# A change to a kernel

A Trainium2 kernel in Tile for eight cores. Each change is traced through the code before it is run; then its result is given, and at the end why.

## The inputs

From the reference program:

~~~python
kernel_name = 'mk_adj_resnorm_d2_adj_r2_7e97f9'
_drawn_inputs = setup_float32
def setup_float32(seed: int=0):
    np.random.seed(seed)
    _w = jnp.asarray
    def _rec_inputs():
        import jax
        import jax.numpy as jnp
        _gk = jax.random.key(0)
        x = -0.000929 + 1 * jax.random.normal(jax.random.fold_in(_gk, 1), (8192, 64), jnp.float32)
        _w = (1.0 + jnp.arange(8192, dtype=jnp.float32)) ** (-0.5)
        _w = _w / _w.mean()
        _pij = jnp.clip(0.000244141 * _w[:, None] * _w[None, :], 0.0, 1.0)
        _a = jax.random.uniform(jax.random.fold_in(_gk, 2), (8192, 8192)) < _pij
        _af = _a.astype(jnp.float32)
        adj = _af
        return (x, adj)
    x, adj = _rec_inputs()
    def _L0_gnn_setup():
        import jax, jax.numpy as jnp
        import numpy as np
        N, D_IN, D_OUT = (8192, 64, 64)
        AVG_DEG = 32.0
        L2_EPS = 1e-12
        key = jax.random.key(0)
        kx, ka, kw, kb = jax.random.split(key, 4)
        X = jax.random.normal(kx, (N, D_IN), dtype=jnp.float32)
        adj = (jax.random.uniform(ka, (N, N)) < AVG_DEG / N).astype(jnp.float32)
        bound = 1.0 / np.sqrt(2 * D_IN)
        W = jax.random.uniform(kw, (2 * D_IN, D_OUT), dtype=jnp.float32, minval=-bound, maxval=bound)
        b = jax.random.uniform(kb, (D_OUT,), dtype=jnp.float32, minval=-bound, maxval=bound)
        return {'X': X, 'adj': adj, 'W': W, 'b': b}
    _L0_gnn_all = _L0_gnn_setup()
    _L0_gnn_in = {k: v for k, v in _L0_gnn_all.items() if k in ('W', 'b')}
    del _L0_gnn_all
    def _L1_gnn_setup():
        import jax, jax.numpy as jnp
        import numpy as np
        HOP = 2
        N = 8192
        HIDDEN = 64
        key = jax.random.key(0)
        k1, k2, k3 = jax.random.split(key, 3)
        user_embs = jax.random.normal(k1, (N, HIDDEN), dtype=jnp.float32)
        adj = jax.random.uniform(k2, (N, N), dtype=jnp.float32)
        limit = float(np.sqrt(6.0 / (2 * HIDDEN + HIDDEN)))
        W = jax.random.uniform(k3, (HOP, 2 * HIDDEN, HIDDEN), dtype=jnp.float32, minval=-limit, maxval=limit)
        return {'user_embs': user_embs, 'adj': adj, 'W': W}
    _L1_gnn_all = _L1_gnn_setup()
    _L1_gnn_in = {k: v for k, v in _L1_gnn_all.items() if k in ('W',)}
    del _L1_gnn_all
    return {'x': x, 'adj': adj, 'L0_gnn_W': _L0_gnn_in['W'], 'L0_gnn_b': _L0_gnn_in['b'], 'L1_gnn_W': _L1_gnn_in['W']}
def setup_float32(seed=0):
    import zlib
    import numpy as np
    out = dict(_drawn_inputs(seed))
    spreads = {}
    factors = {}
    for name, (base, spread) in spreads.items():
        noise = np.random.default_rng([zlib.crc32(name.encode()), seed]).standard_normal(out[name].shape)
        drawn = base * np.exp(spread * noise) if base else spread * noise
        out[name] = jnp.asarray(drawn.astype(out[name].dtype))
    for name, factor in factors.items():
        out[name] = (out[name] * factor).astype(out[name].dtype)
    return out
def setup_inputs():
    return {k: jnp.asarray(v).astype(jnp.bfloat16) for k, v in setup_float32(0).items()}
~~~

## The kernel

This version passes the check below.

~~~python
from concourse import mybir
import concourse.bass as bass
from concourse.masks import make_identity
F32 = mybir.dt.float32
BF = mybir.dt.bfloat16
I32 = mybir.dt.int32
ACT = mybir.ActivationFunctionType
OP = mybir.AluOpType
R = 8
D = 64
KT = 64
ROWS = [128, 256, 256, 256, 128]
C = len(ROWS)
BASE = [sum(ROWS[:c]) for c in range(C)]
GROUPS = [(c, h) for c in range(C) for h in range(ROWS[c] // 64)]
TILE, SLOT, _pair = [], [], []
for c in range(C):
    if ROWS[c] == 256:
        TILE.append(len(set(TILE)))
        SLOT.append([0, 1])
    elif _pair:
        TILE.append(_pair.pop())
        SLOT.append([1])
    else:
        TILE.append(len(set(TILE)))
        SLOT.append([0])
        _pair.append(TILE[-1])
BANK, _used = [], [0, 0]
for c in range(C):
    b = min((0, 1), key=lambda b: (_used[b], b))
    BANK.append((b, _used[b]))
    _used[b] += ROWS[c]
def column(q):
    c = next(c for c in range(C) if TILE[c] == q // 2 and q % 2 in SLOT[c])
    return (BASE[c] + q % 2, 2) if ROWS[c] == 256 else (BASE[c], 1)
ORDER = """
K36 XT K20 XTe T0.0 DV0.0 DA0.0 ED0.0 EA0.0 T0.1 K70 DV0.1 DA0.1 DP0 ED0.1 EA0.1 M0.0 W M0.1 T1.0 DV1.0 DA1.0 PZ EA1.0
ED1.0 T1.1 PZe DA1.1 DP1 DV1.1 M1.0 EA1.1 ED1.1 T2.0 M1.1 ED2.0 EA2.0 DA2.0 DV2.0 T2.1 DV2.1 AE0 DP2 ED2.1
EA2.1 Z0 M2.0 DA2.1 DG0 T3.0 M2.1 A0 EA3.0 T3.1 DA3.0 ED3.0 DV3.1 M3.0 ED3.1 PA0 EA3.1 T4.0 DV3.0 DA3.1 DP3
B0 M3.1 ED4.0 EA4.0 T4.1 DV4.0 DA4.1 M4.0 ED4.1 PB0 EA4.1 T5.0 DV4.1 N0 DA4.0 M4.1 S0 ED5.0 DV5.0 T5.1 EA5.0
DP5 DV5.1 DA5.0 M5.0 ED5.1 EA5.1 T6.0 DA5.1 M5.1 ED6.0 H0.0.1 H0.0.0 H0.0.3 DV6.0 EA6.0 H0.1.3 H0.1.2 H0.1.1
DG1 H0.0.2 T6.1 AE1 DA6.0 DP6 Z1 M6.0 ED6.1 EA6.1 H0.1.0 T7.0 A1 DA6.1 M6.1 ED7.0 PA1 EA7.0 H0.2.0 T7.1
DV6.1 DA7.0 DP7 B1 M7.0 EA7.1 ED7.1 T8.0 PB1 DA7.1 DV7.0 N1 M7.1 EA8.0 ED8.0 H0.2.1 DA8.0 T8.1 DV8.0 S1 DP8
M8.0 DV8.1 EA8.1 ED8.1 DA8.1 T9.0 DV7.1 M8.1 EA9.0 ED9.0 H0.2.2 DA9.0 T9.1 DV9.0 DP9 DA9.1 M9.0 DV9.1 EA9.1
H1.1.1 ED9.1 H1.2.0 H1.2.2 H1.0.3 M9.1 T10.0 DG2 AE2 H0.2.3 DA10.0 Z2 H1.0.2 EA10.0 T10.1 ED10.0 DP10 DA10.1
H1.0.0 A2 M10.0 EA10.1 H1.1.0 ED10.1 H1.2.3 H1.0.1 H1.1.2 DV10.0 T11.0 DA11.0 DV11.0 M10.1 DV10.1 EA11.0
H1.3.0 ED11.0 PA2 DA11.1 H0.3.0 T11.1 DV11.1 DP11 B2 T12.0 EA11.1 M11.0 EA12.0 ED11.1 H1.1.3 DA12.0 H1.2.1
ED12.0 T12.1 DV12.0 DA12.1 M11.1 ED12.1 T13.0 EA12.1 DV12.1 M12.0 ED13.0 EA13.0 H0.3.2 DA13.0 M12.1 PB2
DV13.0 T13.1 DV13.1 DP12 M13.0 DA13.1 ED13.1 T14.0 DV14.0 EA13.1 H1.3.2 ED14.0 H1.3.1 EA14.0 N2 H0.3.1 M13.1
DG3 DA14.0 T14.1 DP14 H0.4.0 AE3 DV14.1 H0.3.3 EA14.1 H1.3.3 Z3 ED14.1 DA14.1 M14.0 S2 A3 T15.0 DA15.0 M14.1
ED15.0 PA3 T15.1 EA15.0 DV15.1 DP15 H2.3.2 DA15.1 B3 M15.0 H2.2.0 EA15.1 H2.4.0 ED15.1 PB3 H2.0.2 H2.3.3
H2.1.1 DV15.0 H0.4.1 N3 M15.1 DG4 H2.4.3 H1.4.3 AE4 H2.1.2 H2.2.2 S3 Z4 H2.3.1 A4 H2.2.1 H1.4.1 H2.0.1
H2.0.0 H0.4.2 H2.1.0 PA4 H2.2.3 B4 H0.4.3 H2.3.0 H2.0.3 H3.2.0 H3.4.0 H3.2.2 PB4 TT H3.0.0 N4 H3.3.0 H3.0.1
H3.4.1 S4 H3.2.3 XU H3.4.3 H3.1.2 XUe H3.0.2 H3.0.3 H3.1.1 H3.2.1 H3.1.3 H4.1.1 H4.0.3 H4.3.0 H4.1.2 H4.2.2
H4.4.1 H4.0.2 H4.2.3 H4.0.0 H4.3.3 H4.1.3 H4.3.2 H4.3.1 H4.0.1 H4.4.2 H4.2.1 H3.3.1 FE0 H4.1.0 FZ0 H4.2.0
H4.4.3 H2.1.3 FT0 FE2 FS0 H3.1.0 H3.3.2 FE1 H1.4.0 H4.4.0 H2.4.1 H3.4.2 FZ1 H3.3.3 FT1 H2.4.2 H1.4.2 FE3 FS1
FZ2 FE4 G0.1 FT2 FS2 G0.4 FZ3 G0.2 FT3 FS3 G0.3 FZ4 FT4 FS4 G0.0
""".split()
SPLIT = [
    (704, 832), (384, 896), (896, 128), (1280, 256), (1088, 960), (960, 832), (1024, 256), (832, 960),
    (896, 640), (576, 960), (384, 640), (704, 320), (960, 576), (1280, 768), (896, 640), (1024, 768),
]
def input_shard_spec():
    shard = ("core_a", "core_b", "hbm")
    return {"adj": (shard, None), "x": (shard, None)}
def kernel(tc, ins, outs):
    nc = tc.nc
    adj, x, out = ins["adj"], ins["x"], outs[0]
    W0, b0, W1 = ins["L0_gnn_W"], ins["L0_gnn_b"], ins["L1_gnn_W"]
    with (
        tc.sbuf_pool(name="big", bufs=1) as big,
        tc.sbuf_pool(name="stage", bufs=4) as stage,
        tc.sbuf_pool(name="wk", bufs=2) as wk,
        tc.psum_pool(name="ps", bufs=1) as ps,
    ):
        xo = big.tile([128, 4, 2, D], BF, name="xo")
        for t in range(4):
            if t > 0 and all(ROWS[TILE.index(k)] == 256 for k in (t - 1, t)):
                continue
            cs = [c for c in range(C) if TILE[c] == t]
            c = cs[0]
            if ROWS[c] == 128:
                step = (BASE[cs[1]] - BASE[c]) // 128
                src = x[:, :].rearrange("(s p) d -> p s d", p=128)[:, BASE[c] // 128 : BASE[c] // 128 + step + 1 : step]
                nc.sync.dma_start(out=xo[:, t], in_=src)
            else:
                n = next((k for k in range(t, 4) if ROWS[TILE.index(k)] == 128), 4) - t
                src = x[BASE[c] : BASE[c] + 256 * n, :].rearrange("(c p s) d -> p c (s d)", c=n, s=2)
                nc.sync.dma_start(out=xo[:, t : t + n], in_=src)
        blank = big.tile([128, 64], BF, name="blank")
        nc.vector.memset(blank[:], 0.0)
        ident = big.tile([128, 128], BF, name="ident")
        make_identity(nc, ident[:])
        nhalf = big.tile([128, 2], F32, name="nhalf")
        nc.vector.memset(nhalf[:], -0.5)
        def chunked(flat):
            v = flat.rearrange("p (t f) -> p t f", t=4)
            return [
                v[:, TILE[c], 512 * SLOT[c][0] : 512 * SLOT[c][-1] + 512]
                .rearrange("p (r f) -> p r f", r=R)
                for c in range(C)
            ]
        x0 = big.tile([128, R, 8 * D], BF, name="x0")
        x1b_ = big.tile([128, R * 8 * D], BF, name="x1r")
        x1r = chunked(x1b_[:])
        x2r = chunked(x0[:].rearrange("p r f -> p (r f)"))
        outr = []
        for c in range(C):
            p0, f0 = 64 * (TILE[c] % 2) + 32 * SLOT[c][0], 2048 * (TILE[c] // 2)
            outr.append(x1b_[p0 : p0 + ROWS[c] // 4, f0 : f0 + 2048].rearrange("p (r h f) -> p r h f", r=R, f=D * len(SLOT[c])))
        AT = [big.tile([128, KT, ROWS[c]], BF, name=f"AT{c}") for c in range(C)]
        wst = big.tile([128, 6, D], BF, name="wst")
        bias = big.tile([128, D], BF, name="bias")
        wpad = big.tile([128, 2, 6, D], BF, name="wpad")
        nc.gpsimd.memset(wpad[:], 0.0)
        warm = big.tile([128, 2], F32, name="warm")
        eps = big.tile([128, 1], F32, name="eps")
        nc.vector.memset(eps[:], 1e-5)
        nc.scalar.activation(out=warm[:], in_=eps[:].broadcast_to([128, 2]), func=ACT.Sqrt)
        def load_weights(layer):
            n = slice(0, 2) if layer == 0 else slice(2, 6)
            for h in range(2):
                src = W0[:, :].rearrange("(n p) d -> p n d", n=2) if layer == 0 else \
                    W1[:, :, :].rearrange("k (n p) d -> p (k n) d", n=2)
                ins = nc.sync.dma_start(out=wst[64 * h : 64 * h + 64, n, :], in_=src)
                if layer == 1:
                    after(ins.ins, loads[-1])
            if layer == 0:
                nc.sync.dma_start(out=bias[:], in_=b0[:].partition_broadcast(128))
        def weights(layer):
            w = slice(0, 2) if layer == 0 else slice(2, 6)
            for h in range(2):
                nc.vector.tensor_copy(out=wpad[64 * h : 64 * h + 64, h, w], in_=wst[64 * h : 64 * h + 64, w])
        w0t, w0b, w0a = wpad[:, :, 0], wpad[:, :, 1], wst[:, 1]
        w1a, w1x = [wst[:, 2], wst[:, 4]], [wpad[:, :, 3], wpad[:, :, 5]]
        groups = [list(range(8))]
        FINISH = [0, 1, 2, 3, 4]
        with tc.collective(
            replica_groups=groups,
            shared_outs=[x0[:], x1b_[:]],
            sems=1 + 3 * C,
        ) as cc:
            sems = list(cc.sems)
            def share(dst, src, repeat="R p f -> S p R f", **sizes):
                s = sems.pop(0)
                n = cc.remote_dma_broadcast_einops(dst, src, remote_sem=s, repeat=repeat, sizes=sizes)
                cc.wait_inc(s, n, acquire=[dst])
            share(x0[:], xo[:].rearrange("p c s d -> p (c s d)"))
            def transposed_pe(srcs):
                t = ps.tile([128, len(srcs), 128], BF, name="tp", tag="epi")
                for k, src in enumerate(srcs):
                    for s in range(2):
                        nc.tensor.transpose(t[64 * s : 64 * s + 64, k, :], src[:, 64 * s : 64 * s + 64], ident[:])
                return t
            def transposed_out(t, nm):
                o = big.tile([128, 4, 128], BF, name=nm)
                nc.vector.tensor_copy(out=o[:], in_=t[:])
                return [o[:, k, :] for k in range(4)]
            def rows(zp, terms):
                for i in range(zp.shape[1]):
                    for k, (lhsT, rhs) in enumerate(terms(i)):
                        for h in range(2):
                            nc.tensor.matmul(
                                zp[64 * h : 64 * h + 64, i, :], lhsT=lhsT[:, 64 * h : 64 * h + 64], rhs=rhs,
                                start=k == 0, stop=k == len(terms(i)) - 1, skip_group_check=True,
                            )
            def own(t4, c):
                return t4[:, TILE[c], SLOT[c][0] : SLOT[c][-1] + 1]
            x1f = big.tile([128, 4, 2, D], F32, name="x1f")
            x1b, x2b, ob = (big.tile([128, 4, 2, D], BF, name=n) for n in ("x1b", "x2b", "ob"))
            def prelude_pe():
                zp = ps.tile([128, 8, D], F32, name="zp", tag="epi")
                rows(zp[:], lambda i: [(xT[i // 2], w0t[:, i % 2, :])])
                return zp
            def prelude_out(zp):
                z = big.tile([128, 4, 2, D], F32, name="z0")
                nc.vector.tensor_tensor(
                    out=z[:].rearrange("p c s d -> p (c s) d"), in0=zp[:],
                    in1=bias[:].unsqueeze(1).broadcast_to([128, 8, D]), op=OP.add,
                )
                return z
            def work(name, c, *shape):
                return wk.tile([128, 2, *shape], F32, name=name)[:, 0 : len(SLOT[c])]
            def kept(name, c, *shape):
                return big.tile([128, 2, *shape], F32, name=f"{name}{c}")[:, 0 : len(SLOT[c])]
            def moments(c, v, keep):
                st, mv, rs = work("st", c, 6), keep("mv", c, 2), keep("rs", c)
                n = len(SLOT[c])
                for s in range(n):
                    nc.vector.bn_stats(out=st[:, s, :], in_=v[:, s, :])
                for s in range(n):
                    nc.vector.bn_aggr(out=mv[:, s, :], in_=st[:, s, :])
                return mv, rs
            def power(t):
                nc.gpsimd.tensor_tensor(out=t, in0=t, in1=nhalf[:, 0 : t.shape[1]], op=OP.pow)
            def normalise(eng, dst, v, mv, rs):
                for s in range(dst.shape[1]):
                    eng.tensor_scalar(
                        out=dst[:, s, :], in0=v[:, s, :], scalar1=mv[:, s, 0:1], scalar2=rs[:, s : s + 1],
                        op0=OP.subtract, op1=OP.mult,
                    )
            dg = [big.tile([128, len(SLOT[c])], F32, name=f"dg{c}") for c in range(C)]
            def evict0(agg, c):
                aT = wk.tile([128, 256], BF, name="aT")[:, 0 : ROWS[c]]
                nc.scalar.copy(out=aT, in_=agg)
                return aT
            def zed(c, aT, xT, wx, wa):
                zp = ps.tile([128, 2, D], F32, name="zq", tag="epi")[:, 0 : len(SLOT[c])]
                rows(zp, lambda i: [(xT[TILE[c]], wx[:, SLOT[c][i], :]), (aT[:, 128 * i : 128 * i + 128], wa)])
                return zp
            def epi_a(c, zp):
                n = len(SLOT[c])
                z, rl, sq, ss = work("z", c, D), work("rl", c, D), work("sq", c, D), work("ss", c)
                for s in range(n):
                    nc.vector.scalar_tensor_tensor(
                        out=z[:, s, :], in0=zp[:, s, :], scalar=dg[c][:, s : s + 1], in1=own(z0, c)[:, s, :],
                        op0=OP.mult, op1=OP.add,
                    )
                for s in range(n):
                    nc.vector.scalar_tensor_tensor(
                        out=sq[:, s, :], in0=z[:, s, :], scalar=0.0, in1=z[:, s, :], op0=OP.max, op1=OP.mult,
                        accum_out=ss[:, s : s + 1],
                    )
                if c < C - 1:
                    nc.vector.tensor_scalar(out=ss, in0=ss, scalar1=1e-24, scalar2=None, op0=OP.max)
                return z, rl, ss
            def epi_a_root(c, z, rl, ss):
                if c < C - 1:
                    power(ss)
                else:
                    nc.scalar.activation(out=ss, in_=ss, func=ACT.Sqrt)
            def epi_b(c, z, rl, ss):
                nc.vector.tensor_scalar(out=rl, in0=z, scalar1=0.0, scalar2=None, op0=OP.max)
                if c == C - 1:
                    nc.vector.tensor_scalar(out=ss, in0=ss, scalar1=1e-12, scalar2=None, op0=OP.max)
                    nc.vector.reciprocal(out=ss, in_=ss)
                v = kept("v", c, D)
                for s in range(len(SLOT[c])):
                    nc.vector.scalar_tensor_tensor(
                        out=v[:, s, :], in0=rl[:, s, :], scalar=ss[:, s : s + 1], in1=own(xo, c)[:, s, :], op0=OP.mult, op1=OP.add
                    )
                mv, rs = moments(c, v, kept)
                if c < C - 1:
                    nc.vector.tensor_scalar(out=rs, in0=mv[:, :, 1], scalar1=1e-5, scalar2=None, op0=OP.add)
                return v, mv, rs
            def epi_b_root(c, v, mv, rs):
                if c < C - 1:
                    power(rs)
                else:
                    nc.scalar.activation(out=rs, in_=mv[:, :, 1], func=ACT.Sqrt, bias=eps[:])
            def epi_n(c, v, mv, rs):
                if c == C - 1:
                    nc.vector.reciprocal(out=rs, in_=rs)
                normalise(nc.vector if c == C - 1 else nc.gpsimd, own(x1b, c), v, mv, rs)
            def epi_d(c, v, mv, rs):
                normalise(nc.gpsimd, own(x1f, c), v, mv, rs)
            loads = []
            def after(ins, earlier):
                tc.add_manual_dep(
                    ins, earlier.name,
                    mybir.DependencyInfo(mybir.DependencyClass.Sync, mybir.DependencyReason.DATA),
                    reason="short load queue",
                )
            def queued(ins):
                loads.append(ins.ins)
                if len(loads) == 4:
                    load_weights(0)
                elif len(loads) == 64:
                    load_weights(1)
                if len(loads) > 4:
                    after(ins.ins, loads[-5])
            def load(g):
                c, h = GROUPS[g]
                a = stage.tile([128, 4, 1024], BF, name="a")
                src = adj[BASE[c] : BASE[c] + ROWS[c], :]
                for q in range(4):
                    if ROWS[c] == 256:
                        n = 2048 * h + 1024 * (q // 2)
                        part = src.rearrange("(p b) n -> p b n", b=2)[:, q % 2, n : n + 1024]
                    else:
                        n = 4096 * h + 1024 * q
                        part = src[:, n : n + 1024]
                    queued(nc.sync.dma_start(out=a[:, q, :], in_=part))
                return a
            def turn(g, a, k2):
                c, hh = GROUPS[g]
                nb = ROWS[c] // 128
                nk = 16 // nb
                tq = [ps.tile([128, nk, nb, 64], BF, name=f"tq{k2}{h}") for h in range(2)]
                for i in range(2):
                    for j in sorted(range(8), key=lambda j: column(j)[0]):
                        first, step = column(j)
                        k, b = (j, i) if nb == 2 else (8 * i + j, 0)
                        for h in range(2):
                            src = a[64 * h : 64 * h + 64, 2 * k2 + i, first : first + 127 * step + 1 : step]
                            nc.tensor.transpose(tq[h][:, k, b, :], src, ident[64 * h : 64 * h + 64, 64 * h : 64 * h + 64])
                return tq
            def turned(g, k2, tq, eng):
                c, hh = GROUPS[g]
                nb = ROWS[c] // 128
                nk = 16 // nb
                k0 = hh * 2 * nk + k2 * nk
                at = AT[c][:, k0 : k0 + nk, :].bitcast(I32).rearrange("p k (b h w) -> p k b h w", b=nb, h=2)
                if eng == 0:
                    nc.vector.tensor_copy(out=at[:, :, :, 0], in_=tq[0][:].bitcast(I32))
                else:
                    nc.scalar.copy(out=at[:, :, :, 1], in_=tq[1][:].bitcast(I32))
            def gather0(g, agg, half):
                c, h = GROUPS[g]
                nk = 4096 // ROWS[c]
                for kt in range(nk * h + nk // 2 * half, nk * h + nk // 2 * (half + 1)):
                    r, q = kt // 8, kt % 8
                    hp = (kt % 2) * 64
                    nc.tensor.matmul(
                        agg[hp : hp + 64, :], lhsT=x0[:, r, q * D : (q + 1) * D], rhs=AT[c][:, kt, :],
                        start=kt < 2, stop=kt >= KT - 2, skip_group_check=True,
                    )
            dsum = [big.tile([128, 2, 9], F32, name=f"dsum{c}") for c in range(C)]
            dacc = [big.tile([128, 2, 256], F32, name=f"dacc{k}") for k in range(2)]
            for c in range(C):
                nc.vector.memset(dsum[c][:], 0.0)
            junk = big.tile([128, 1280], BF, name="junk")
            junkv = big.tile([128, 512], BF, name="junkv")
            def pairsum(dst, in0, in1):
                nc.vector.scalar_tensor_tensor(
                    out=junkv[:, 0 : in0.shape[-1]], in0=in0, scalar=1.0, in1=in1, op0=OP.mult, op1=OP.add, accum_out=dst
                )
            def halves(g, a):
                order = "p (k b) n -> p b k n" if ROWS[GROUPS[g][0]] == 256 else "p (b k) n -> p b k n"
                return a[:].rearrange(order, b=2)
            def degrees_act(g, a, b):
                c, h = GROUPS[g]
                na = SPLIT[g][0]
                nc.scalar.activation(
                    out=junk[:, 0:na].rearrange("p (k n) -> p k n", k=2), in_=halves(g, a)[:, b, :, 0 : na // 2],
                    func=ACT.Copy, accum_out=dsum[c][:, b, h : h + 1],
                )
            def degrees_dve(g, a, b):
                c, h = GROUPS[g]
                na, nv = SPLIT[g]
                v = halves(g, a)[:, b, :, na // 2 : (na + nv) // 2]
                pairsum(dsum[c][:, b, 4 + h : 5 + h], v[:, 0], v[:, 1])
            def degrees_pool(g, a):
                c, h = GROUPS[g]
                da = dacc[c % 2][:].rearrange("p b (k n) -> p b k n", k=2)
                parts = [halves(g, a)[:, :, :, k : k + 128] for k in range(sum(SPLIT[g]) // 2, 1024, 128)]
                if h > 0:
                    parts = [da] + parts
                for part in parts[1:]:
                    for b in range(2):
                        nc.gpsimd.tensor_tensor(out=da[:, b], in0=parts[0][:, b], in1=part[:, b], op=OP.add)
                    parts[0] = da
            def degree(c):
                da = dacc[c % 2]
                for b in range(2):
                    pairsum(dsum[c][:, b, 8:9], da[:, b, 0:128], da[:, b, 128:256])
                if len(SLOT[c]) == 2:
                    nc.vector.tensor_reduce(out=dg[c][:], in_=dsum[c][:], axis=mybir.AxisListType.X, op=OP.add)
                else:
                    nc.vector.tensor_reduce(
                        out=dg[c][:], in_=dsum[c][:].rearrange("p b k -> p (b k)"), axis=mybir.AxisListType.X, op=OP.add
                    )
                nc.vector.tensor_scalar(out=dg[c][:], in0=dg[c][:], scalar1=1.0, scalar2=1.0, op0=OP.add, op1=OP.max)
                nc.vector.reciprocal(out=dg[c][:], in_=dg[c][:])
            class Hop:
                def __init__(self, k, xr, tags):
                    self.bank = [ps.tile([128, 512], F32, name=f"acc{k}{j}", tag=tags[j]) for j in range(2)]
                    self.acc = [self.bank[b][:, f : f + ROWS[c]] for c, (b, f) in enumerate(BANK)]
                    self.xr, self.fresh = xr, [2, 2]
                def piece(self, cp, c, part=range(R)):
                    for r in part:
                        for i, s in enumerate(SLOT[cp]):
                            hp = (i if len(SLOT[cp]) == 2 else r % 2) * 64
                            b = BANK[c][0]
                            nc.tensor.matmul(
                                self.acc[c][hp : hp + 64, :],
                                lhsT=self.xr[cp][:, r, i * D : (i + 1) * D],
                                rhs=AT[c][:, r * 8 + 2 * TILE[cp] + s, :],
                                start=self.fresh[b] > 0, stop=r == R - 1,
                                skip_group_check=True,
                            )
                            self.fresh[b] -= 1
            hop1 = Hop(0, x1r, ["acc0", "acc1"])
            G = len(GROUPS)
            engines = {mybir.EngineType.PE, mybir.EngineType.Pool, mybir.EngineType.DVE, mybir.EngineType.Activation}
            with tc.manual_schedule(engines=engines):
                readers = {
                    g: [t for t in ORDER if t[:-2] in (f"T{g}", f"DA{g}", f"DV{g}") or t == f"DP{g}"] for g in range(G)
                }
                blocks, tq, agg, aT, zp, st, xb, fT = {}, {}, {}, {}, {}, {}, {}, {}
                def tiles(t):
                    return [t[:, k].rearrange("p s d -> p (s d)") for k in range(4)]
                def feed():
                    while len(blocks) < G and (len(blocks) < 4 or not readers[len(blocks) - 4]):
                        blocks[len(blocks)] = load(len(blocks))
                def stage1(kind, n):
                    c = n[0]
                    if kind == "T":
                        tq[n[0], n[1]] = turn(n[0], blocks[n[0]], n[1])
                    elif kind in ("ED", "EA"):
                        turned(n[0], n[1], tq[n[0], n[1]], kind == "EA")
                    elif kind == "M":
                        c, h = GROUPS[n[0]]
                        if h == 0 and n[1] == 0:
                            agg[c] = ps.tile([128, 256], F32, name="agg")[:, 0 : ROWS[c]]
                        gather0(n[0], agg[c], n[1])
                    elif kind == "DA":
                        degrees_act(n[0], blocks[n[0]], n[1])
                    elif kind == "DV":
                        degrees_dve(n[0], blocks[n[0]], n[1])
                    elif kind == "DP":
                        degrees_pool(n[0], blocks[n[0]])
                    elif kind == "AE":
                        aT[c] = evict0(agg[c], c)
                    elif kind == "Z":
                        zp[c] = zed(c, aT[c], xT, w0b, w0a)
                    elif kind == "DG":
                        degree(c)
                    elif kind == "A":
                        st[c] = epi_a(c, zp[c])
                    elif kind == "PA":
                        epi_a_root(c, *st[c])
                    elif kind == "B":
                        st[c] = epi_b(c, *st[c])
                    elif kind == "PB":
                        epi_b_root(c, *st[c])
                    elif kind == "N":
                        epi_n(c, *st[c])
                    elif kind == "S":
                        share(x1r[c], own(x1b, c).rearrange("p s d -> p (s d)"))
                    elif kind == "H":
                        hop1.piece(n[0], n[1], range(2 * n[2], 2 * n[2] + 2))
                    elif kind == "FE":
                        aT[c] = evict0(hop1.acc[c], c)
                    elif kind == "FZ":
                        zp[c] = zed(c, aT[c], x1T, w1x[0], w1a[0])
                    elif kind == "FT":
                        nc.scalar.activation(out=own(x2b, c), in_=zp[c], func=ACT.Tanh)
                    elif kind == "FS":
                        share(x2r[c], own(x2b, c).rearrange("p s d -> p (s d)"))
                    else:
                        raise ValueError(kind)
                hop2 = None
                for token in ORDER:
                    feed()
                    kind = token.rstrip("0123456789.")
                    n = [int(k) for k in token[len(kind) :].split(".") if k]
                    if kind == "K":
                        for _ in range(n[0]):
                            nc.tensor.matmul(
                                hop1.bank[0][0:64, 0:64], lhsT=blank[:], rhs=blank[:], start=True, stop=True, skip_group_check=True
                            )
                    elif token == "XT":
                        xT = transposed_pe(tiles(xo))
                    elif token == "XTe":
                        xT = transposed_out(xT, "xT")
                    elif token == "W":
                        weights(0)
                    elif token == "PZ":
                        z0 = prelude_pe()
                    elif token == "PZe":
                        z0 = prelude_out(z0)
                    elif token == "TT":
                        weights(1)
                        nc.scalar.activation(out=warm[:], in_=warm[:], func=ACT.Tanh)
                    elif token == "XU":
                        x1T = transposed_pe(tiles(x1b))
                    elif token == "XUe":
                        x1T = transposed_out(x1T, "x1T")
                        for c in range(C):
                            epi_d(c, *st[c])
                    elif kind == "G":
                        hop2 = hop2 or Hop(1, x2r, ["tq00", "tq10"])
                        hop2.piece(n[0], n[1])
                    else:
                        stage1(kind, n)
                    for g in readers:
                        if token in readers[g]:
                            readers[g].remove(token)
                def finish2(c, aT):
                    zp = zed(c, aT, x2T, w1x[1], w1a[1])
                    x3, v = work("x3", c, D), work("v", c, D)
                    nc.scalar.activation(out=x3, in_=zp, func=ACT.Tanh)
                    nc.vector.tensor_tensor(out=v, in0=x3, in1=own(x1f, c), op=OP.add)
                    yield
                    mv, rs = moments(c, v, work)
                    if c == FINISH[-1]:
                        nc.scalar.activation(out=rs, in_=mv[:, :, 1], func=ACT.Sqrt, bias=eps[:])
                        nc.vector.reciprocal(out=rs, in_=rs)
                    else:
                        nc.vector.tensor_scalar(out=rs, in0=mv[:, :, 1], scalar1=1e-5, scalar2=None, op0=OP.add)
                        power(rs)
                    yield
                    for k, eng in zip(range(len(SLOT[c])), (nc.vector, nc.gpsimd)):
                        normalise(eng, own(ob, c)[:, k : k + 1], v[:, k : k + 1], mv[:, k : k + 1], rs[:, k : k + 1])
                    share(outr[c], own(ob, c).rearrange("p s d -> p (s d)"), "R (p h) f -> S p R h f", h=4 // len(SLOT[c]))
                    nc.sync.dma_start(
                        out=out[:, :].rearrange("(r n) d -> r n d", r=R)[:, BASE[c] : BASE[c] + ROWS[c], :]
                        .rearrange("r (p q) d -> p r (q d)", q=4),
                        in_=outr[c].rearrange("p r h f -> p r (h f)"),
                    )
                before = None
                for c in FINISH:
                    for k, cp in enumerate(FINISH[1:]):
                        hop2.piece(cp, c)
                        if k == 1 and before is None:
                            x2T = transposed_out(transposed_pe(tiles(x2b)), "x2T")
                        if k == 0 and before is not None:
                            out_steps = finish2(before, aT)
                            next(out_steps)
                            next(out_steps)
                            if before != FINISH[-2]:
                                next(out_steps, None)
                    aT, before = evict0(hop2.acc[c], c), c
                last_steps = finish2(before, aT)
                next(last_steps)
                next(out_steps, None)
                next(last_steps)
                next(last_steps, None)
~~~

## The check

Each version is built for the chip and then run in the instruction-level simulator with its race detector on. The run must end, and the outputs must be finite and agree with the reference within bounds. A version can fail by a data race, a semaphore race, a deadlock, NaN or inf, wrong values, a read of memory that it has not written, or a refusal by the build. The simulator fills memory that was never written with NaN and refuses most reads of bytes that still belong to an earlier tile. Tile gives a tile its slot at its first write; tiles of one tag take their slots in the order in which the code first writes them, while other ready work may be reordered; a deadlock over slots is found when the kernel is built.

## Change 1, to the kernel above

~~~diff
--- before.py
+++ after.py
@@ -35,30 +35,30 @@
     return (BASE[c] + q % 2, 2) if ROWS[c] == 256 else (BASE[c], 1)
 ORDER = """
 K36 XT K20 XTe T0.0 DV0.0 DA0.0 ED0.0 EA0.0 T0.1 K70 DV0.1 DA0.1 DP0 ED0.1 EA0.1 M0.0 W M0.1 T1.0 DV1.0 DA1.0 PZ EA1.0
-ED1.0 T1.1 PZe DA1.1 DP1 DV1.1 M1.0 EA1.1 ED1.1 T2.0 M1.1 ED2.0 EA2.0 DA2.0 DV2.0 T2.1 DV2.1 AE0 DP2 ED2.1
-EA2.1 Z0 M2.0 DA2.1 DG0 T3.0 M2.1 A0 EA3.0 T3.1 DA3.0 ED3.0 DV3.1 M3.0 ED3.1 PA0 EA3.1 T4.0 DV3.0 DA3.1 DP3
-B0 M3.1 ED4.0 EA4.0 T4.1 DV4.0 DA4.1 M4.0 ED4.1 PB0 EA4.1 T5.0 DV4.1 N0 DA4.0 M4.1 S0 ED5.0 DV5.0 T5.1 EA5.0
-DP5 DV5.1 DA5.0 M5.0 ED5.1 EA5.1 T6.0 DA5.1 M5.1 ED6.0 H0.0.1 H0.0.0 H0.0.3 DV6.0 EA6.0 H0.1.3 H0.1.2 H0.1.1
-DG1 H0.0.2 T6.1 AE1 DA6.0 DP6 Z1 M6.0 ED6.1 EA6.1 H0.1.0 T7.0 A1 DA6.1 M6.1 ED7.0 PA1 EA7.0 H0.2.0 T7.1
-DV6.1 DA7.0 DP7 B1 M7.0 EA7.1 ED7.1 T8.0 PB1 DA7.1 DV7.0 N1 M7.1 EA8.0 ED8.0 H0.2.1 DA8.0 T8.1 DV8.0 S1 DP8
-M8.0 DV8.1 EA8.1 ED8.1 DA8.1 T9.0 DV7.1 M8.1 EA9.0 ED9.0 H0.2.2 DA9.0 T9.1 DV9.0 DP9 DA9.1 M9.0 DV9.1 EA9.1
-H1.1.1 ED9.1 H1.2.0 H1.2.2 H1.0.3 M9.1 T10.0 DG2 AE2 H0.2.3 DA10.0 Z2 H1.0.2 EA10.0 T10.1 ED10.0 DP10 DA10.1
-H1.0.0 A2 M10.0 EA10.1 H1.1.0 ED10.1 H1.2.3 H1.0.1 H1.1.2 DV10.0 T11.0 DA11.0 DV11.0 M10.1 DV10.1 EA11.0
-H1.3.0 ED11.0 PA2 DA11.1 H0.3.0 T11.1 DV11.1 DP11 B2 T12.0 EA11.1 M11.0 EA12.0 ED11.1 H1.1.3 DA12.0 H1.2.1
-ED12.0 T12.1 DV12.0 DA12.1 M11.1 ED12.1 T13.0 EA12.1 DV12.1 M12.0 ED13.0 EA13.0 H0.3.2 DA13.0 M12.1 PB2
-DV13.0 T13.1 DV13.1 DP12 M13.0 DA13.1 ED13.1 T14.0 DV14.0 EA13.1 H1.3.2 ED14.0 H1.3.1 EA14.0 N2 H0.3.1 M13.1
-DG3 DA14.0 T14.1 DP14 H0.4.0 AE3 DV14.1 H0.3.3 EA14.1 H1.3.3 Z3 ED14.1 DA14.1 M14.0 S2 A3 T15.0 DA15.0 M14.1
-ED15.0 PA3 T15.1 EA15.0 DV15.1 DP15 H2.3.2 DA15.1 B3 M15.0 H2.2.0 EA15.1 H2.4.0 ED15.1 PB3 H2.0.2 H2.3.3
-H2.1.1 DV15.0 H0.4.1 N3 M15.1 DG4 H2.4.3 H1.4.3 AE4 H2.1.2 H2.2.2 S3 Z4 H2.3.1 A4 H2.2.1 H1.4.1 H2.0.1
-H2.0.0 H0.4.2 H2.1.0 PA4 H2.2.3 B4 H0.4.3 H2.3.0 H2.0.3 H3.2.0 H3.4.0 H3.2.2 PB4 TT H3.0.0 N4 H3.3.0 H3.0.1
-H3.4.1 S4 H3.2.3 XU H3.4.3 H3.1.2 XUe H3.0.2 H3.0.3 H3.1.1 H3.2.1 H3.1.3 H4.1.1 H4.0.3 H4.3.0 H4.1.2 H4.2.2
-H4.4.1 H4.0.2 H4.2.3 H4.0.0 H4.3.3 H4.1.3 H4.3.2 H4.3.1 H4.0.1 H4.4.2 H4.2.1 H3.3.1 FE0 H4.1.0 FZ0 H4.2.0
-H4.4.3 H2.1.3 FT0 FE2 FS0 H3.1.0 H3.3.2 FE1 H1.4.0 H4.4.0 H2.4.1 H3.4.2 FZ1 H3.3.3 FT1 H2.4.2 H1.4.2 FE3 FS1
-FZ2 FE4 G0.1 FT2 FS2 G0.4 FZ3 G0.2 FT3 FS3 G0.3 FZ4 FT4 FS4 G0.0
+ED1.0 T1.1 PZe DA1.1 DP1 M1.0 DV1.1 EA1.1 ED1.1 T2.0 M1.1 ED2.0 EA2.0 DA2.0 DV2.0 T2.1 DG0 DP2 AE0 DA2.1 Z0
+M2.0 ED2.1 EA2.1 T3.0 A0 M2.1 EA3.0 DV3.0 ED3.0 DA3.0 T3.1 DV3.1 M3.0 PA0 ED3.1 EA3.1 DP3 DV2.1 T4.0 DA3.1
+B0 M3.1 ED4.0 EA4.0 DV4.0 T4.1 DA4.0 DV4.1 M4.0 PB0 ED4.1 DP4 T5.0 EA4.1 DA4.1 M4.1 ED5.0 N0 DV5.0 T5.1 S0
+EA5.0 DV5.1 DP5 DA5.0 ED5.1 M5.0 T6.0 EA5.1 DA5.1 ED6.0 M5.1 DV6.0 T6.1 AE1 DV6.1 DP6 EA6.0 DG1 H0.0.0 Z1
+EA6.1 H0.0.1 H0.0.2 H0.1.1 M6.0 DA6.1 ED6.1 H0.1.3 H0.1.2 H0.1.0 H0.0.3 T7.0 A1 DA6.0 H0.2.0 M6.1 ED7.0 PA1
+T7.1 EA7.0 DV7.0 DP7 DA7.1 M7.0 ED7.1 EA7.1 T8.0 B1 DA7.0 H0.2.1 M7.1 EA8.0 DV8.0 DA8.0 PB1 T8.1 ED8.0 DP8
+DV7.1 M8.0 EA8.1 ED8.1 T9.0 DA8.1 N1 DV8.1 H0.2.2 M8.1 ED9.0 EA9.0 S1 T9.1 DV9.0 DA9.0 DP9 M9.0 DV9.1 EA9.1
+ED9.1 DA9.1 T10.0 M9.1 ED10.0 EA10.0 H0.2.3 DA10.0 DV10.0 T10.1 DV10.1 H1.2.0 DP10 AE2 ED10.1 H1.0.2 EA10.1
+H1.1.1 Z2 DG2 DA10.1 H1.2.2 H0.3.0 H1.1.0 H1.0.0 H1.2.3 A2 M10.0 H1.3.0 DA11.0 H1.0.3 H1.0.1 DV11.0 H1.1.3
+PA2 M10.1 DV11.1 DP11 T11.0 B2 DA11.1 H1.2.1 H1.1.2 ED11.0 T11.1 PB2 EA11.0 N2 DV12.0 DA12.0 T12.0 ED11.1
+EA11.1 M11.0 DP12 ED12.0 EA12.0 H0.3.1 H1.3.1 DA12.1 DV12.1 T12.1 T13.0 ED12.1 EA12.1 M11.1 DA13.0 DV13.0
+H0.3.2 M12.0 ED13.0 EA13.0 T13.1 DV13.1 DA13.1 H1.3.2 ED13.1 M12.1 DV14.0 S2 T14.0 EA13.1 DG3 DA14.0 M13.0
+DP14 H0.3.3 H1.3.3 EA14.0 ED14.0 M13.1 DA14.1 T14.1 DV14.1 DV15.0 T15.0 AE3 EA14.1 ED14.1 Z3 EA15.0 H0.4.0
+H2.3.2 A3 M14.0 DA15.0 H2.2.0 H2.1.0 ED15.0 PA3 H2.1.2 DA15.1 H2.4.0 H1.4.1 DV15.1 M14.1 T15.1 B3 M15.0
+EA15.1 ED15.1 PB3 H0.4.1 H2.0.1 H2.3.3 DG4 H1.4.0 N3 H2.4.3 M15.1 H1.4.3 H0.4.3 H2.3.0 AE4 H2.2.2 S3 Z4
+H2.1.1 A4 H2.0.0 H2.0.3 H0.4.2 H2.1.3 H2.2.1 PA4 H2.0.2 H1.4.2 B4 H2.2.3 H2.4.2 H2.3.1 H3.2.0 H3.2.2 PB4
+H3.4.2 TT H3.3.1 N4 H3.3.0 S4 H3.4.3 XU H3.1.2 XUe H3.4.0 H3.4.1 H3.1.3 H3.0.3 H3.0.2 H3.0.0 H3.0.1 H3.2.3
+H4.0.3 H4.2.3 H4.1.2 H4.0.2 H4.1.1 H4.3.2 H4.1.3 H4.0.1 H4.3.1 H4.2.2 H4.4.1 H4.0.0 H4.2.1 H4.4.0 H4.2.0 FE0
+H4.1.0 H4.3.3 FZ0 H4.3.0 H3.1.1 FT0 H4.4.2 FS0 H3.3.2 H3.3.3 H4.4.3 H3.1.0 FE3 H3.2.1 FE1 H2.4.1 FE2 FZ1 FE4
+G0.3 FT1 FS1 G0.0 FZ2 G0.2 FT2 FS2 G0.4 FZ3 G0.1 FT3 FS3 FZ4 FT4 FS4
 """.split()
 SPLIT = [
-    (704, 832), (384, 896), (896, 128), (1280, 256), (1088, 960), (960, 832), (1024, 256), (832, 960),
-    (896, 640), (576, 960), (384, 640), (704, 320), (960, 576), (1280, 768), (896, 640), (1024, 768),
+    (448, 576), (512, 1024), (768, 256), (1280, 256), (1280, 512), (1088, 448), (1088, 192), (512, 1024),
+    (1280, 512), (448, 832), (1024, 512), (1280, 512), (512, 512), (1088, 960), (896, 640), (1216, 832),
 ]
 def input_shard_spec():
     shard = ("core_a", "core_b", "hbm")
~~~

### Trace

1. Hunks in order.
 - ORDER: everything after the first line is re-sequenced. It sets the per-engine order of turns (tags `tq00`..`tq11`, one buffer each), `agg` (one buffer), the `epi` PSUM tag (one buffer), `aT` in `wk` (two buffers), `stage` blocks (four), the `acc0`/`acc1` banks, and the shares S/FS.
 - SPLIT: all sixteen pairs except entry 3 change the column shares of the ACT, DVE and Pool degree sums, touching `junk`, `junkv`, `dsum` and `dacc`.

2. SPLIT widths. `junk` has 1280 columns and the largest na is 1280. `junkv` holds nv/2, at most 1024/2 = 512. Both fit. The Pool parts start at sum/2 in steps of 128. Group 0: 512, so four parts. Group 6: 640, three parts. Group 8: 896, one part. Groups 13 and 15: 1024, none. All starts are multiples of 128, so no part overruns column 1024.

3. Is `dacc` initialised at each first group? With h = 0 there is no `[da] +` prefix, so two parts are needed for a write. Groups 0, 2, 6, 10, 14 have 4, 4, 3, 2, 2. ORDER drops DP15 (no part there), keeps DP13 absent, and adds DP4 for group 4's one part at 896. DP14 writes `dacc[0]` before `degree(4)` reads it. Reuse: DG0 precedes DP6, DG1 precedes DP10, DG2 precedes DP14. Every column is counted once.

4. Blocks. `feed` loads g when `readers[g-4]` is empty. T4.0 needs group 0, finished on lines 1 and 2. T6.0 needs DV2.1, which stands just before T4.0. DA11.0 needs DV7.1, before M8.0. DV15.0 needs group 11, ended by T11.1. No missing `blocks` key appears.

5. Turn slots. T2.1 follows `EA1.1 ED1.1`; T8.0 follows ED7.0 and EA7.0; T13.0 follows `ED12.0 EA12.0`; T15.1 follows `EA14.1 ED14.1`. Each earlier turn has both readers in place first. M10.0 follows AE2, M14.0 follows AE3, so `agg` also turns over in order.

6. Do hop-1 pieces read AT before it is written? Piece p uses kt 16p to 16p+15. H0.2.0 needs group 6, whose ED6.1 is earlier on that line. H0.3.3 needs group 13; `EA13.1` is earlier. H0.4.0 needs turn 14.0, and H2.4.3 needs turn 15.1; both are evicted before. H1.2.0 follows S1, H2.3.2 follows S2, H3.2.0 follows S3, H4.0.3 follows S4. These reads have writers.

7. Accumulator start. Bank 0 is first hit by H0.0.0: r = 0 writes partitions 0-63, r = 1 writes 64-127, both with `self.fresh[b] > 0`. Bank 1 starts with H0.1.1, r = 2 and 3, the same two halves. The Trainium skill's PSUM page says a first matmul clears the bits of its whole bank over the quadrants it writes; here each half is cleared once, before any sum exists there.

8. The tail of hop 1. The new order reads `FE0 H4.1.0 H4.3.3 FZ0 ... FT0 ... FS0 ... FE3 H3.2.1 FE1 H2.4.1 FE2 FZ1 FE4 G0.3 FT1 FS1 G0.0 FZ2 G0.2 FT2 ... FZ3`. Each FE calls `evict0`, which takes `wk.tile([128, 256], BF, name="aT")` from a pool with `bufs=2`, and writes it by `nc.scalar.copy`. Only the matching FZ reads it, on PE. How many `aT` tiles are live?

9. By hand:
 - FE0 takes a slot and FZ0 frees it.
 - FE3 and FE1 then occupy both slots. FE3's is freed only by FZ3, FE1's by FZ1.
 - FE2 is a third tile. It can go only after FZ1 frees a slot. FZ1 on PE needs FE1 and the `epi` slot released by FT0, both earlier, so with any-free-slot allocation FE2 can proceed after FZ1.
 - FE4 then finds FE3's slot (until FZ3) and FE2's slot (until FZ2) taken.

10. Can FZ2 run while FE4 waits? `zed` takes `ps.tile([128, 2, D], F32, name="zq", tag="epi")` in a pool with `bufs=1`. FZ1's `zq` holds that one slot until its reader FT1, `nc.scalar.activation(out=own(x2b, c), in_=zp[c], func=ACT.Tanh)`, has run. FT1 is a ScalarE instruction placed after FE4, and `manual_schedule(engines=engines)` names Activation and PE, so ORDER fixes both streams.

11. The cycle is therefore: FE4 waits for FZ2 (or FZ3) to free an `aT` slot; FZ2 waits for FT1 to free `epi`; FT1 stands behind FE4 on ScalarE. FZ3 is no way out, being later on PE than FZ2. If slots rotate strictly instead, FE2 takes FE3's slot and waits for FZ3, which sits behind FZ2, which reads FE2's output: a cycle sooner still.

12. Does the earlier order hold the same number? There, FE2 and FE1 are live, FZ1 and FT1 run before FE3, and FZ2 runs before FE4. At most two `aT` tiles are ever live, and neither wait closes. The new order alone creates the third live tile.

13. Remaining places: in hop 2, G0.x follows FS0, and tags `tq00`/`tq10` are free after group 15's evictions. XU follows N0 to N4 and XUe precedes FZ0. Nothing further fails there.

14. Weighing: degree sums, AT coverage and accumulator starts hold. The slot cycle among FE4, FZ2 and FT1 depends on no timing, only on the fixed order of ScalarE and PE with two `aT` slots and one `epi` slot. The forecast is a deadlock over slots, found when the kernel is built.

Verdict before the run: it deadlocks (chance of passing: 4 in 100).

### Result

The version deadlocked.

~~~text
concourse.bass_interp.DeadlockException: Deadlock detected!
Tile aT_2568 (needed by I-2569, InstTensorCopy from kernel.py::205) is waiting for a slot of tag 'aT' (without tag= or offset=, a tile's tag is its name) of pool 'wk' (bufs=2); all of that tag's slots are held by aT_2545, aT_2557.
Tile zq_2591 (needed by I-2592, InstMatmult from kernel.py::163) is waiting for a slot of tag 'epi' of pool 'ps' (bufs=1); all of that tag's slots are held by zq_2559.
If the tiles on a line above must be live at the same time, raise bufs= for their tag or give some of them another tag.
Core 0, ins I-2580, InstActivation from kernel.py::438 deadlocked waiting for instruction I-2569, InstTensorCopy from kernel.py::205 to start in instruction I-2580
Core 0, ins I-2581, InstRemoteDMABroadcastHostgenTriggerAnt from kernel.py::146 deadlocked waiting for instruction I-2580, InstActivation from kernel.py::438 to complete in instruction I-2581
Core 0, ins I-2582, InstRemoteWaitInc from kernel.py::147 deadlocked waiting for instruction I-2581, InstRemoteDMABroadcastHostgenTriggerAnt from kernel.py::146 to complete in instruction I-2582
Core 0, ins I-2593, InstMatmult from kernel.py::163 deadlocked waiting for instruction I-2592, InstMatmult from kernel.py::163 to start in instruction I-2593
Core 0, ins I-2594, InstMatmult from kernel.py::163 deadlocked waiting for instruction I-2592, InstMatmult from kernel.py::163 to start in instruction I-2594
Core 0, ins I-2596, InstMatmult from kernel.py::163
~~~

## Trying a fix

Step 11 found it. `aT_2568` with I-2569 is FE4's; its holders `aT_2545` and `aT_2557` are FE3's and FE2's. `zq_2591` with I-2592 is FZ2's, held by FZ1's `zq_2559` until FT1, I-2580. FE4 must follow FZ2 in ORDER.

~~~diff
--- before.py
+++ after.py
@@ -54,6 +54,6 @@
 H3.4.2 TT H3.3.1 N4 H3.3.0 S4 H3.4.3 XU H3.1.2 XUe H3.4.0 H3.4.1 H3.1.3 H3.0.3 H3.0.2 H3.0.0 H3.0.1 H3.2.3
 H4.0.3 H4.2.3 H4.1.2 H4.0.2 H4.1.1 H4.3.2 H4.1.3 H4.0.1 H4.3.1 H4.2.2 H4.4.1 H4.0.0 H4.2.1 H4.4.0 H4.2.0 FE0
-H4.1.0 H4.3.3 FZ0 H4.3.0 H3.1.1 FT0 H4.4.2 FS0 H3.3.2 H3.3.3 H4.4.3 H3.1.0 FE3 H3.2.1 FE1 H2.4.1 FE2 FZ1 FE4
-G0.3 FT1 FS1 G0.0 FZ2 G0.2 FT2 FS2 G0.4 FZ3 G0.1 FT3 FS3 FZ4 FT4 FS4
+H4.1.0 H4.3.3 FZ0 H4.3.0 H3.1.1 FT0 H4.4.2 FS0 H3.3.2 H3.3.3 H4.4.3 H3.1.0 FE3 H3.2.1 FE1 H2.4.1 FE2 FZ1
+G0.3 FT1 FS1 G0.0 FZ2 FE4 G0.2 FT2 FS2 G0.4 FZ3 G0.1 FT3 FS3 FZ4 FT4 FS4
 """.split()
 SPLIT = [
~~~

FT1 now precedes FE4 on ScalarE, so `epi` frees, FZ2 runs and releases FE2's `aT` for FE4. FE2 stays a third tile in ORDER, but its wait ends with FZ1, which needs nothing behind FE2; the message shows it holding a slot. FE4 still follows all twenty H pieces of chunk 4 and precedes FZ4. The main risk is a fault that the build stop hid; a recount of pieces, degree sums and slots finds none. Chance of passing: 91 in 100.

The patched version passed the check.

The pass confirms that the patch cures the cycle for the check; the patched version was not run on a chip. It gives up the change's place for FE4 ahead of FT1 and keeps the rest. "FE4 must follow FZ2" is too strong: by the code, FE4 need only follow FT1, since FZ2 on PE can then run and free a slot while ScalarE waits. FE2, before FZ1, still opens a third `aT` tile.

## Why change 1 failed

On an engine whose order is fixed, a wait for a slot is safe only if the instruction that frees the slot needs nothing that stands behind the waiting one on that engine. The rule comes from the bufs counts and the order that `tc.manual_schedule(engines=engines)` fixes, and the message confirms it. The first kernel had `FT1` before `FE3` and `FZ2` before `FE4`, so neither wait could close.

On a chip. The build stops while the instructions are being ordered, so no program exists and nothing reaches a chip.

The trace in hindsight. The forecast was right, and by the real cause: steps 9 to 11 found the cycle among FE4, FZ2 and FT1, and the patched version passed once FE4 stood behind the other two.

Step 1 is false in "all sixteen pairs except entry 3": entry 14, `(896, 640)`, is unchanged too, so fourteen pairs differ. Step 4 is false in "finished on lines 1 and 2": every reader of group 0's block stands on line 1, which changes nothing. Step 7 is false in "Bank 0 is first hit by H0.0.0" and in "each half is cleared once": the K36, K20 and K70 matmuls write `hop1.bank[0][0:64, 0:64]` with `start=True` before that, so the lower half of bank 0 is cleared many times. All of them come before the first sum, so the conclusion of step 7 stands.

Step 9 assumed that any free slot serves, and step 11 kept strict rotation open. The message settles this: the holders are FE3's and FE2's tiles, so FE2 took the slot that FE1 left, and the strict branch did not occur.

The trace named no second fault, and the pass of the patched version shows none that the build stop had hidden.

To carry over. When a hand-fixed engine order is re-sequenced, count the live tiles of each tag at every new allocation. If one must wait, check that the instruction which frees its slot does not need, directly or through other instructions, anything that stands later on the waiting engine's queue, be it data or a slot.
